# A change to a kernel

A Trainium2 kernel in raw Bass. Each change is traced through the code before it is run; then its result is given, and at the end why.

## The inputs

From the reference program:

~~~python
kernel_name = 'mk_gnn_preln_d2_gnn_r8_42a9e3'
~~~

The reference program's inputs, by name, type and shape:

~~~text
x: float32 [6250, 128]
src: int32 [106250]
dst: int32 [106250]
edge_attr_64: float32 [106250, 64]
edge_weight: float32 [106250]
L0_gnn_W: float32 [128, 128]
L0_gnn_b_lin: float32 [128]
L0_gnn_alpha: float32 [1, 4, 64]
L0_gnn_bias: float32 [128]
L1_gnn_We1: float32 [64, 128]
L1_gnn_be1: float32 [128]
L1_gnn_We2: float32 [128, 128]
L1_gnn_be2: float32 [128]
L1_gnn_Wt: float32 [1, 128]
L1_gnn_bt: float32 [128]
L1_gnn_Wn1: float32 [256, 128]
L1_gnn_bn1: float32 [128]
L1_gnn_Wn2: float32 [128, 128]
L1_gnn_bn2: float32 [128]
~~~

## The kernel

This version passes the check below. Parts that the changes do not touch are left out, as marked.

~~~python
from contextlib import ExitStack
import concourse.bass as bass
from concourse import mybir
from concourse.alu_op_type import AluOpType as ALU
P = 128
N = 6250
E = 106250
CH = 128
EC = 64
HEADS = 4
HC = CH // HEADS
SH = 2
NB = (N + P - 1) // P
NPAD = NB * P
UA = 3
UNITS_A = -(-NB // UA)
X_PARTS = [(0, 1), (1, 2), (2, 4), (4, 6), (6, 8), (8, 11), (11, 14), (14, UNITS_A)]
UB = 4
UNITS = -(-NB // UB)
TG = 4
GE = TG * P
RG = 8
HALF = RG // 2
GROUPS = -(-E // (GE * RG)) * RG
TILES = GROUPS * TG
ROUNDS = GROUPS // RG
EPAD = TILES * P
RT = RG * TG
ACCW = (N + P + P - 1) // P * P
BIG = 1.0e38
EPS = 1e-5
LCOL = 5
RW = CH + SH
FW = CH + HEADS
Q4 = P // TG
RING = 3 * RG
SPAN_SIZES = [HALF] + [RG] * (ROUNDS - 1) + [HALF]
SPANS = [(sum(SPAN_SIZES[:r]), z) for r, z in enumerate(SPAN_SIZES)]
TURNS = len(SPANS)
RAW_TURNS = 2
WCOL = 4 * SH * (RT + 2)
CARRY = WCOL + 2 * SH * (RT + 2)
# ... lines 43 to 51 stand in the diff
PROJ_SLOTS = 3
LINE_SLOTS = 3
ACT_BATCH = 16
ACT_TURNS = 4
ACT_ROUND = P // ACT_TURNS
ACT_TILES0 = [SPANS[r][0] * TG + 1 for r in range(ACT_TURNS + 2, TURNS, ACT_TURNS)]
SHORT = E // P
EMPTY = range(SHORT, TILES)
BATCH = 16
ENDS = [max(0, N - max(0, E - (g + 1) * GE)) // P if g < GROUPS - 1 else NB for g in range(GROUPS)]
FIRST_END = next(g for g in range(GROUPS) if ENDS[g] > 0)
PARTS = GROUPS - FIRST_END
CUTS = [0] + ENDS[FIRST_END:]
assert all(0 < y - x <= TG for x, y in zip(CUTS, CUTS[1:]))
LAST, CLOSE = TURNS - 1, TURNS - 2
STAGES = [0, SPANS[LAST][0] - FIRST_END, PARTS]
assert STAGES == [0, 9, 13] and SPANS[CLOSE][1] == RG
PART_SLOTS = 4
ACT_ROWS = 4
ACT_STEP = P // ACT_ROWS
ACT_TILES = [g * TG for g in range(ACT_STEP + 2, GROUPS, ACT_STEP)]
assert sum(SPAN_SIZES) == GROUPS and all(z % HALF == 0 for z in SPAN_SIZES)
def gnn_layers(nc, a, out, table1, table2, table3):
    fp32, bf16, i32 = mybir.dt.float32, mybir.dt.bfloat16, mybir.dt.int32
    ACT = mybir.ActivationFunctionType
    AX = mybir.AxisListType
    ds = bass.ds
    ctx = ExitStack()
    with ctx:
        ctx.enter_context(nc.allow_non_contiguous_dma(reason="columns of 128 numbers"))
        def sb(name, shape, dt=fp32, st=ctx):
            return st.enter_context(nc.sbuf_tensor(name, shape, dt))
        def sem(name):
            return ctx.enter_context(nc.semaphore(name))
        pair = [ctx.enter_context(nc.psum_tensor(f"pair{n}", [P, 2, 512], fp32)) for n in range(2)]
        upper = [ctx.enter_context(nc.psum_tensor(f"bank{n}", [P, 512], fp32)) for n in range(4, 8)]
        bank = [pair[n // 2][:, n % 2, :] for n in range(4)] + [b[:, :] for b in upper]
        both_sums = [pair[n][:, :, :] for n in range(2)]
        row_sums = [bank[0], bank[2]]
        stat_sums = [bank[1], bank[3]]
        x_rows = sb("x_rows", [P, NB, CH])
        feat = sb("feat", [P, NB, FW])
        logit = feat[:, :, CH:]
        acc2 = sb("acc2", [P, 2, ACCW])
        acc = acc2[:, 0, :]
        acc_w = acc2[:, 1, :]
        ident = sb("ident", [P, P])
        iota_row = sb("iota_row", [P, P])
        iota_col = sb("iota_col", [P, 1])
        iota_int = sb("iota_int", [P, P], i32)
        iota_cint = sb("iota_cint", [P, 1], i32)
        eps_col = sb("eps_col", [P, 1])
        dst_rel = sb("dst_rel", [P, TILES])
        dst_first = sb("dst_first", [1, TILES], i32)
        index = sb("index", [P, TILES], i32)
        onehot = sb("onehot", [P, 2, TG, P])
        count = sb("count", [P, NB])
        bn2_all = sb("bn2_all", [P, CH])
        wn2 = sb("wn2", [P, CH])
        x1_out = sem("x1_out")
        first_in, idx_in, dst_in, rel_done = (sem(n) for n in ("first_in", "idx_in", "dst_in", "rel_done"))
        with ExitStack() as st:
            rows0 = sb("rows0", [P, RING * TG, RW], st=st)
            spare = rows0[:, GROUPS % RING * TG:RING * TG, :].rearrange("p t c -> p (t c)")
            spare_after = GROUPS - GROUPS % RING
            sums_t, top, den = (spare[:, o * NB:(o + m) * NB].rearrange("p (b c) -> p b c", b=NB) for o, m in ((0, LCOL + SH), (8, HEADS), (12, HEADS)))
            parts = spare[:, 16 * NB:24 * NB].rearrange("p (k b c) -> p k b c", k=2, b=NB)
            part = spare[:, 24 * NB:24 * NB + PART_SLOTS * TG * CH].rearrange("p (k m c) -> p k m c", k=PART_SLOTS, c=CH)
            own_scale, sum_scale = parts[:, 1], parts[:, 0]
            rows_x = sb("rows_x", [P, LINE_SLOTS, RW], st=st)
            line_index = sb("line_index", [1, (len(LINE_TILES) + 1) * P], i32, st)
            bias_all = sb("bias_all", [P, CH], st=st)
            dst_int = sb("dst_int", [P, TILES], i32, st)
            act_index0 = dst_int[0:1, 0:len(ACT_TILES0) * P]
            first_all = sb("first_all", [P, TILES], i32, st)
            dn = sb("dn", [SH * (RT + 2) - 2, 2, P + 2], i32, st)
            line = sb("line", [SH * (RT + 2) - 2, P + 2], st=st)
            wide = [SH * (RT + 2) - 2, P]
            ends = sb("ends", wide, st=st)
            pen_f = sb("pen_f", wide, st=st)
            pen_b = sb("pen_b", wide, st=st)
            head_pen = sb("head_pen", wide, st=st)
            tail_pen = sb("tail_pen", wide, st=st)
            row_pen = sb("row_pen", [SH * (RT + 2) - 2, 2], st=st)
# ... lines 136 to 142 stand in the diff
            delta = sb("delta", [1, 2, SH], st=st)
            select = sb("select", [1, SH, P], st=st)
            select_w = sb("select_w", [1, SH, P], st=st)
            factor = sb("factor", [P, 1], st=st)
            factor_w = sb("factor_w", [P, 1], st=st)
            edge_w = sb("edge_w", [P, 2, RT, LCOL], st=st)
            sizes = sorted({z for _, z in SPANS})
            pens = {z: sb(f"pens{z}", [1, 2, SH * (z * TG + 2)], st=st) for z in sizes}
            edge_of = {z: sb(f"edge_of{z}", [1, 2, SH * (z * TG + 2)], st=st) for z in sizes}
            runs = {z: sb(f"runs{z}", [1, 2, SH * (z * TG + 2)], st=st) for z in sizes}
            lg_cols = {z: sb(f"lg_cols{z}", [P, SH * (z * TG + 2)], st=st) for z in sizes}
            normed = sb("normed", [P, 2, UA, CH], st=st)
            feats_t = sb("feats_t", [P, 2, UA * P], st=st)
            moments0 = sb("moments0", [P, WORK * UA, 6], st=st)
            mean_var0 = sb("mean_var0", [P, WORK * UA, 2], st=st)
            rows_w = moments0[:, :, :].rearrange("p m s -> p (m s)")[:, 0:2 * RW].rearrange("p (k c) -> p k c", k=2)
            std0 = sb("std0", [P, WORK * UA], st=st)
            rstd0 = sb("rstd0", [P, WORK * UA], st=st)
            shift0 = sb("shift0", [P, WORK * UA], st=st)
            w0 = sb("w0", [P, CH], st=st)
            w0_t = sb("w0_t", [P, CH], st=st)
            w0_ext = sb("w0_ext", [P, FW], st=st)
            alpha_bd = sb("alpha_bd", [P, HEADS], st=st)
            blin_col = sb("blin_col", [P, 1], st=st)
            blin_rep = sb("blin_rep", [P, P], st=st)
            bias_ext = sb("bias_ext", [P, FW], st=st)
            x_in = [sem(f"x_in{c}") for c in range(len(X_PARTS))]
            w_in, alpha_in, blin_in, const_set, iota_done, sel_done = (
                sem(n) for n in ("w_in", "alpha_in", "blin_in", "const_set", "iota_done", "sel_done"))
            w_t, w_tc, blin_done, wa_done, wa_copied, ba_ready = (sem(n) for n in ("w_t", "w_tc", "blin_done", "wa_done", "wa_copied", "ba_ready"))
            moments_in, mean_done, std0_done, rstd_in, norm_done, normed_in, turned, copied, projected, rows_done, logits_in, table_out = (
                sem(n) for n in ("moments_in", "mean_done", "std0_done", "rstd_in", "norm_done", "normed_in", "turned", "copied", "projected", "rows_done",
                                 "logits_in", "table_out"))
            zero_done, w2_in, raw_idx_in, own_t, own_in = (sem(n) for n in ("zero_done", "w2_in", "raw_idx_in", "own_t", "own_in"))
            def starts(w):
                return min(w * UA, NB) if w < UNITS_A else (w - UNITS_A) * UA
            def size(w):
                return (NB - (UNITS_A - 1) * UA) if w == UNITS_A - 1 else UA
            def ahead(w):
                return sum(size(v) for v in range(w))
            def taken(w):
                s = slice(starts(w), starts(w) + size(w))
                return x_rows[:, s, :] if w < UNITS_A else rows0[:, s, 0:CH]
            def given(w):
                s = slice(starts(w), starts(w) + size(w))
                return feat[:, s, :] if w < UNITS_A else rows0[:, s, :]
            def width(w):
                return FW if w < UNITS_A else RW
            def kept(w):
                return slice(w * UA, w * UA + size(w))
            def product(w):
                return bank[4 + w % 3][:, 0:size(w) * width(w)].rearrange("p (m n) -> p m n", n=width(w))
            def converted(r):
                last = (SPANS[r][0] + SPANS[r][1]) * TG
                return UNITS_A + -(-last // UA)
            bias_in, biased, dn_used, set_done, sc = (
                sem(n) for n in ("bias_in", "biased", "dn_used", "set_done", "sc"))
            dn_in = [sem(f"dn_in{q}") for q in range(2)]
            (pen_ready, pen_turned, lg_kept, lg_turned, seg_ready, ends_turned, rows_ready, carry_turned, delta_ready, spread, shift_ready,
             top_ready, w_ready, w_turned, ew_ready, factor_done) = (
                sem(n) for n in ("pen_ready", "pen_turned", "lg_kept", "lg_turned", "seg_ready", "ends_turned", "rows_ready", "carry_turned",
                                 "delta_ready", "spread", "shift_ready", "top_ready", "w_ready", "w_turned", "ew_ready", "factor_done"))
            oh0, scaled0, agg0, acc0 = (sem(n) for n in ("oh0", "scaled0", "agg0", "acc0"))
            half_in = [sem(f"half_in{s}") for s in range(RING // HALF)]
            line_in = [sem(f"line_in{s}") for s in range(LINE_SLOTS)]
            line_index_in = sem("line_index_in")
            act_row_in = [sem(f"act_row_in{s}") for s in range(2)]
            act_index0_in = sem("act_index0_in")
            sw_t, b_chain, e_in, e_done, s_t, cb_ready, ca_ready, owned, own, sums_kept, parted, mixed, count_kept, tail_in = (
                sem(n) for n in ("sw_t", "b_chain", "e_in", "e_done", "s_t", "cb_ready", "ca_ready", "owned", "own", "sums_kept", "parted", "mixed",
                                 "count_kept", "tail_in"))
            def blocks_of(u):
                return slice(CUTS[u], CUTS[u + 1])
            def spread_of(u):
                return CUTS[u + 1] - CUTS[u]
            def heads(v):
                return v.rearrange("p b (h c) -> p b h c", c=HC)
            def per_head(v, u, n):
                return v[:, blocks_of(u), 0:n].unsqueeze(3).broadcast_to([P, spread_of(u), n, HC])
            def block_rows(b, u):
                return b[:, 0:spread_of(u) * P].rearrange("p (m c) -> p m c", c=CH)
            def stage(i):
                return slice(CUTS[STAGES[i]], CUTS[STAGES[i + 1]])
            def stage_of(u):
                return next(i for i in range(2) if u < STAGES[i + 1])
            turns_taken = ["t0", "t1", "t2", "t3", "t4", "t5", "t6", "t7", "t8", "s0", "s1", "s2", "s3", "t9", "t10", "t11", "t12",
                           "s4", "s5", "s6", "s7", "s8", "s9", "s10", "s11", "s12"]
            def stat_bank(u):
                return bank[6 + turns_taken.index(f"t{u}") % 2]
            def sum_bank(u):
                return bank[6 + turns_taken.index(f"s{u}") % 2]
            def tiles(r):
                return SPANS[r][1] * TG
            def pitch(r):
                return tiles(r) + 2
            def lines(r):
                return SH * pitch(r) - 2
            def groups(r):
                return range(SPANS[r][0], SPANS[r][0] + SPANS[r][1])
            def gathered_until(g):
                own = [n for n in range((g // HALF + 1) * HALF * TG) if n // TG % RING // HALF == g % RING // HALF and n not in LINE_TILES and n not in ACT_TILES0 and n not in EMPTY]
                return 16 * len(own)
            def line_total(j):
                return 16 * P * (j // LINE_SLOTS + 1)
            def row_of(n):
                if n in LINE_TILES:
                    return rows_x[:, LINE_TILES.index(n) % LINE_SLOTS, :]
                if n in ACT_TILES0:
                    return rows_w[:, ACT_TILES0.index(n) % 2, :]
                return rows0[:, n % (RING * TG), :]
            def ring_parts(r):
                n, end = SPANS[r][0] * TG, (SPANS[r][0] + SPANS[r][1]) * TG
                cuts = sorted({n, end, *(x for x in range(n, end) if x % (RING * TG) == 0), *(x + d for x in LINE_TILES + ACT_TILES0 for d in (0, 1) if n <= x + d < end)})
# ... lines 256 to 262 left out
            def first_sync(sp):
# ... lines 264 to 267 left out
                def halo(r):
                    at = sum(SH * pitch(q) for q in range(r))
                    sp.dma_start(dn[0:lines(r), r % 2, :], a["dst_halo"][at:at + lines(r), :]).then_inc(dn_in[r % 2], 16)
                regs = [sp.alloc_register(f"line{q}") for q in range(BATCH)]
                def line(j):
                    if j >= LINE_SLOTS:
                        sp.wait_ge(agg0, LINE_TILES[j - LINE_SLOTS] // TG + 1)
# ... lines 275 to 300 left out
                for j in range(len(LINE_TILES)):
                    line(j)
                sp.wait_ge(agg0, SHORT // TG - RING + 1)
                for o in range(0, E % P, BATCH):
                    fill = min(BATCH, E % P - o)
                    sp.load(regs[0:fill], line_index[0:1, len(LINE_TILES) * P + o:len(LINE_TILES) * P + o + fill])
# ... lines 307 to 313 left out
            def first_gpsimd(gp):
# ... lines 315 to 323 left out
                for n in range(RAW):
                    gp.indirect_dma_start(rows0[:, n, 0:CH], None, a["x"],
                                          bass.IndirectOffsetOnAxis(index[:, n:n + 1], 0)).then_inc(half_in[n // (TG * HALF)], 16)
                gp.wait_ge(idx_in, 16)
                gp.wait_ge(table_out, 16 * UNITS_A)
                for g in range(RAW // TG, GROUPS):
                    if g >= RING:
                        gp.wait_ge(agg0, g - RING + 1)
                    for n in range(g * TG, (g + 1) * TG):
                        if n not in LINE_TILES and n not in ACT_TILES0 and n not in EMPTY:
                            gp.indirect_dma_start(rows0[:, n % (RING * TG), :], None, table1,
                                                  bass.IndirectOffsetOnAxis(index[:, n:n + 1], 0)).then_inc(half_in[g % RING // HALF], 16)
# ... lines 336 to 339 left out
                def own_term(u):
                    gp.wait_ge(owned, u + 1)
                    gp.wait_ge(mixed, u + 1)
                    gp.tensor_tensor(x_rows[:, blocks_of(u), 0:SH * HC], x_rows[:, blocks_of(u), 0:SH * HC], feat[:, blocks_of(u), 0:SH * HC],
                                     ALU.add).then_inc(own, 1)
# ... lines 345 to 352 left out
            def first_vector(dve):
                regs = [dve.alloc_register(f"first0_{q}") for q in range(HALF * TG)]
# ... lines 355 to 370 left out
                def statistics(w):
# ... lines 372 to 374 left out
                    if w >= UNITS_A:
                        for s in range(starts(w) // (TG * HALF), (starts(w) + size(w) - 1) // (TG * HALF) + 1):
                            dve.wait_ge(half_in[s], 16 * TG * HALF)
# ... lines 378 to 388 left out
                def evacuate(w):
# ... lines 390 to 393 left out
                    dve.tensor_tensor(given(w), product(w), bias_ext[:, 0:width(w)].unsqueeze(1).broadcast_to([P, size(w), width(w)]),
                                      ALU.add).then_inc(rows_done, 1)
# ... lines 396 to 436 left out
                def scan_rows(r):
# ... lines 438 to 440 left out
                    note(dve.tensor_tensor_scan(fore[0:n, :], pen_f[0:n, :], bank[4][0:n, 0:P], -BIG, ALU.add, ALU.max))
                    settle()
                    dve.tensor_tensor_scan(seg_max[0:n, ::-1], pen_b[0:n, ::-1], fore[0:n, ::-1], -BIG, ALU.add, ALU.max).then_inc(seg_ready, 1)
                def scan_row_ends(r):
# ... lines 445 to 448 left out
                    dve.tensor_tensor_scan(runs[z][:, 0, :], pens[z][:, 0, :], edge_of[z][:, 0, :], -BIG, ALU.add, ALU.max).then_inc(rows_ready, 1)
                    dve.tensor_tensor_scan(runs[z][:, 1, ::-1], pens[z][:, 1, ::-1], edge_of[z][:, 1, ::-1], -BIG, ALU.add, ALU.max).then_inc(rows_ready, 1)
# ... lines 451 to 456 left out
                def full_maxima(r):
                    n = lines(r)
                    dve.wait_ge(carry_turned, r + 1)
                    note(dve.scalar_tensor_tensor(with_prev[0:n, :], head_pen[0:n, :], bank[5][0:n, CARRY:CARRY + 1], seg_max[0:n, :], ALU.add, ALU.max))
                    settle()
                    note(dve.scalar_tensor_tensor(top0[0:n, :], tail_pen[0:n, :], bank[5][0:n, CARRY + 1:CARRY + 2], with_prev[0:n, :], ALU.add, ALU.max))
                    settle()
                    dve.tensor_tensor(shifted[0:n, :], bank[4][0:n, 0:P], top0[0:n, :], ALU.subtract).then_inc(shift_ready, 1)
                    dve.tensor_tensor(weights[0:n, 1, :], top0[0:n, :], ends[0:n, :], ALU.mult).then_inc(top_ready, 1)
                def first_of(g):
                    dve.load(regs, dst_first[0:1, g * TG:(g + HALF) * TG])
                    return [dve.snap(v, min_val=0, max_val=N) for v in regs]
                def rescale(r, at):
                    dve.wait_ge(factor_done, 2 * (r + 1))
                    note(dve.tensor_scalar(acc[:, ds(at[0], 1)], acc[:, ds(at[0], 1)], factor[:, 0:1], None, ALU.mult))
                    note(dve.tensor_scalar(acc_w[:, ds(at[0], 1)], acc_w[:, ds(at[0], 1)], factor_w[:, 0:1], None, ALU.mult))
# ... lines 473 to 475 left out
                def add(n, v):
                    if n:
                        dve.wait_ge(acc0, n)
                    dve.tensor_tensor(acc2[:, :, ds(v, P)], acc2[:, :, ds(v, P)], both_sums[n // TG % 2][:, :, n % TG * P:(n % TG + 1) * P],
                                      ALU.add).then_inc(acc0, 1)
                def sum_group(g, at):
                    dve.wait_ge(agg0, g + 1)
                    for t in range(TG):
                        if g + 2 < GROUPS:
                            mask((g + 2) * TG + t)
                        add(g * TG + t, at[t])
# ... lines 487 to 505 left out
                at = first_of(0)
                dve.wait_ge(zero_done, 2 * ZERO_PARTS + 1)
                dve.wait_ge(own_in, UNITS_A)
                rescale(0, at)
# ... lines 510 to 514 left out
                def gather_stats(u):
                    dve.wait_ge(sw_t, u + 1)
                    dve.tensor_reduce(sums_t[:, blocks_of(u), 0:LCOL], block_rows(stat_bank(u), u).rearrange("p b (t c) -> p b c t", t=TG)[:, :, 0:LCOL, :],
                                      AX.X, ALU.add).then_inc(sums_kept, 1)
                def maxima_of(i):
                    s = stage(i)
                    dve.wait_ge(sums_kept, STAGES[i + 1])
                    link(dve.tensor_tensor(top[:, s, :], sums_t[:, s, SH + 1:], logit[:, s, :], ALU.max))
                    dve.tensor_tensor(parts[:, 0, s, :], sums_t[:, s, SH + 1:], top[:, s, :], ALU.subtract).then_inc(e_in, 1)
                    dve.tensor_tensor(parts[:, 1, s, :], logit[:, s, :], top[:, s, :], ALU.subtract).then_inc(e_in, 1)
                    dve.tensor_copy(count[:, s], sums_t[:, s, SH:SH + 1].rearrange("p b o -> p (b o)")).then_inc(count_kept, 1)
                def shares(i):
                    s = stage(i)
                    m = s.stop - s.start
                    dve.wait_ge(e_done, i + 1)
                    dve.tensor_tensor(den[:, s, 0:SH], sums_t[:, s, 0:SH], sum_scale[:, s, 0:SH], ALU.mult).then_inc(b_chain, 1)
                    link(dve.tensor_tensor(den[:, s, SH:], sums_t[:, s, SH:SH + 1].broadcast_to([P, m, SH]), sum_scale[:, s, SH:], ALU.mult))
                    linked[0] += 1
                    dve.wait_ge(b_chain, linked[0])
                    link(dve.tensor_tensor(den[:, s, :], den[:, s, :], own_scale[:, s, :], ALU.add))
                    link(dve.reciprocal(den[:, s, :], den[:, s, :]))
                    dve.tensor_tensor(own_scale[:, s, :], own_scale[:, s, :], den[:, s, :], ALU.mult).then_inc(cb_ready, 1)
                    dve.tensor_tensor(sum_scale[:, s, :], sum_scale[:, s, :], den[:, s, :], ALU.mult).then_inc(ca_ready, 1)
                def scaled_sums(u):
                    dve.wait_ge(ca_ready, stage_of(u) + 1)
                    dve.wait_ge(s_t, u + 1)
                    if u >= PART_SLOTS:
                        dve.wait_ge(mixed, u - PART_SLOTS + 1)
                    dve.tensor_tensor(heads(part[:, u % PART_SLOTS, 0:spread_of(u)]), heads(block_rows(sum_bank(u), u)), per_head(sum_scale, u, HEADS),
                                      ALU.mult).then_inc(parted, 1)
                def mix(u):
                    dve.wait_ge(parted, u + 1)
                    dve.tensor_tensor(x_rows[:, blocks_of(u), :], x_rows[:, blocks_of(u), :], part[:, u % PART_SLOTS, 0:spread_of(u)], ALU.add).then_inc(mixed, 1)
                for r in range(1, LAST):
                    span = groups(r - 1)
                    for k, g in enumerate(span):
                        if k and k % HALF == 0:
                            at = first_of(g)
                        sum_group(g, at[k % HALF * TG:(k % HALF + 1) * TG])
                        if g < NB:
                            dve.tensor_tensor(x_rows[:, g, :], x_rows[:, g, :], bias_all[:, :], ALU.add).then_inc(biased, 1)
                        if k == 0:
                            penalties(r)
                        if k == 2:
                            keep_row_penalties(r)
                    at = first_of(groups(r)[0])
                    scan_rows(r)
                    scan_row_ends(r)
                    full_maxima(r)
                    dve.wait_ge(acc0, (span[-1] + 1) * TG)
                    rescale(r, at)
                dve.wait_ge(biased, NB)
                dve.wait_ge(agg0, spare_after)
                link(dve.tensor_copy(sums_t[:, :, LCOL:], logit[:, :, SH:]))
                logits_at, ends_at, carries_at, _ = parts_after(LAST)
                for k, g in enumerate(groups(CLOSE)):
                    if k == HALF:
                        at = first_of(g)
                    sum_group(g, at[k % HALF * TG:(k % HALF + 1) * TG])
                    if k == 0:
                        penalties(LAST)
                    if k == 2:
                        keep_row_penalties(LAST)
                    if k == logits_at:
                        scan_rows(LAST)
                    if k == ends_at:
                        scan_row_ends(LAST)
                    if k == carries_at:
                        full_maxima(LAST)
                    if k >= 1:
                        gather_stats(k - 1)
                g1 = SPANS[LAST][0]
                at = first_of(g1)
                gather_stats(7)
                gather_stats(8)
                maxima_of(0)
                dve.wait_ge(acc0, g1 * TG)
                rescale(LAST, at)
                shares(0)
                sum_group(g1, at[0:TG])
                scaled_sums(0)
# ... lines 596 to 611 stand in the diff
                mix(4)
                scaled_sums(6)
                mix(5)
                scaled_sums(7)
                mix(6)
                scaled_sums(8)
                mix(7)
                scaled_sums(9)
                mix(8)
                scaled_sums(10)
                mix(9)
                scaled_sums(11)
                mix(10)
                scaled_sums(12)
                mix(11)
                mix(12)
                dve.wait_ge(count_kept, 2)
            def first_tensor(pe):
                pe.wait_ge(w_in, 16)
                pe.wait_ge(sel_done, 3)
                pe.transpose(bank[7][:, 0:P], w0[:, :], ident[:, :]).then_inc(w_t, 1)
                pe.wait_ge(w_tc, 1)
                pe.wait_ge(alpha_in, 16 * HEADS)
                pe.matmul(bank[7][:, P:P + HEADS], w0_t[:, :], alpha_bd[:, :], start=True, stop=True)
                pe.wait_ge(blin_done, 1)
                pe.matmul(bank[7][:, P + 8:P + 8 + HEADS], blin_rep[:, :], alpha_bd[:, :], start=True, stop=True).then_inc(wa_done, 1)
                def turn(w):
                    pe.wait_ge(normed_in, ahead(w + 1))
                    if w >= 2:
                        pe.wait_ge(copied, w - 1)
                    for j in range(size(w)):
                        last = pe.transpose(row_sums[w % 2][:, j * P:(j + 1) * P], normed[:, w % 2, j, :], ident[:, :])
                    last.then_inc(turned, 1)
                def project(w):
                    if w == 0:
                        pe.wait_ge(wa_copied, 2)
                    pe.wait_ge(copied, w + 1)
                    if w >= 3:
                        pe.wait_ge(rows_done, w - 2)
                    for j in range(size(w)):
                        last = pe.matmul(product(w)[:, j, :], feats_t[:, w % 2, j * P:(j + 1) * P], w0_ext[:, 0:width(w)], start=True, stop=True)
                    last.then_inc(projected, 1)
                for s in range(WORK + 1):
                    if s < WORK:
                        turn(s)
                    if s >= 1:
                        project(s - 1)
                def turn_own(w):
                    if w == 0:
                        pe.wait_ge(logits_in, UNITS_A)
                        pe.wait_ge(copied, WORK)
                    if w >= 2:
                        pe.wait_ge(own_in, w - 1)
                    for j in range(size(w)):
                        last = pe.transpose(row_sums[w % 2][:, j * P:(j + 1) * P], feat[:, starts(w) + j, 0:CH], ident[:, :])
                    last.then_inc(own_t, 1)
                for w in range(UNITS_A):
                    turn_own(w)
                pe.wait_ge(set_done, 5 + 2 * SH + 3 * len(sizes))
                def turn_penalties(r):
                    n, step = lines(r), SH * pitch(r)
                    pe.wait_ge(pen_ready, r + 1)
                    for way in range(2):
                        last = pe.transpose(bank[5][0:1, way * step:way * step + n], row_pen[0:n, way:way + 1], ident[0:n, 0:n])
                    last.then_inc(pen_turned, 1)
                def turn_logits(r):
                    n = lines(r)
                    pe.wait_ge(lg_kept, sum(len(ring_parts(q)) for q in range(r + 1)))
                    pe.transpose(bank[4][0:n, 0:P], lg_cols[SPANS[r][1]][:, 0:n], ident[:, :]).then_inc(lg_turned, 1)
                def turn_row_ends(r):
                    n, step = lines(r), SH * pitch(r)
                    pe.wait_ge(seg_ready, r + 1)
                    for way, col in enumerate((P - 1, 0)):
                        last = pe.transpose(bank[5][0:1, (2 + way) * step:(2 + way) * step + n], seg_max[0:n, col:col + 1], ident[0:n, 0:n])
                    last.then_inc(ends_turned, 1)
                def turn_carries(r):
                    n = lines(r)
                    pe.wait_ge(rows_ready, 2 * (r + 1))
                    for way in range(2):
                        last = pe.matmul(bank[5][0:n, CARRY + way:CARRY + way + 1], runs[SPANS[r][1]][:, way, 2 * way:2 * way + n], ident[0:1, 0:1], start=True, stop=True)
# ... lines 692 to 706 left out
                def sum_group(r, g):
                    k = g - SPANS[r][0]
                    if k == 0:
                        pe.wait_ge(ew_ready, 2 * (r + 1))
                    pe.wait_ge(oh0, (g + 1) * TG)
                    if g >= 2:
                        pe.wait_ge(acc0, (g - 1) * TG)
                    for t in range(TG):
                        pe.matmul(stat_sums[g % 2][t * Q4:t * Q4 + LCOL, t * P:(t + 1) * P], edge_w[:, r % 2, k * TG + t, :], onehot[:, g % 2, t, :],
                                  start=True, stop=True)
                    if k == 0:
                        spread_delta(r)
                    pe.wait_ge(scaled0, (g + 1) * TG * SH)
                    for t in range(TG):
                        last = pe.matmul(row_sums[g % 2][:, t * P:(t + 1) * P], row_of(g * TG + t)[:, 0:CH], onehot[:, g % 2, t, :], start=True, stop=True)
                    last.then_inc(agg0, 1)
# ... lines 723 to 746 left out
                for r in range(1, LAST):
                    for k, g in enumerate(groups(r - 1)):
                        sum_group(r - 1, g)
# ... lines 750 to 756 left out
                for k, g in enumerate(groups(CLOSE)):
                    sum_group(CLOSE, g)
# ... lines 759 to 772 left out
                g1 = SPANS[LAST][0]
                sum_group(LAST, g1)
                turn_sums(0)
                turn_sums(1)
                sum_group(LAST, g1 + 1)
                turn_sums(2)
                sum_group(LAST, g1 + 2)
                turn_sums(3)
                turn_stats(9)
                sum_group(LAST, g1 + 3)
# ... lines 783 to 786 left out
            def first_scalar(act):
# ... lines 788 to 800 left out
                def normalize(w):
# ... lines 802 to 804 left out
                    for j in range(size(w)):
                        at = w * UA + j
                        act.activation(normed[:, w % 2, j, :], taken(w)[:, j, :], ACT.Relu, scale=rstd0[:, at:at + 1],
                                       bias=shift0[:, at:at + 1]).then_inc(normed_in, 1)
# ... lines 809 to 820 left out
                act.activation(blin_rep[:, :], ident[:, :], ACT.Identity, bias=blin_col[:, 0:1], scale=0.0).then_inc(blin_done, 1)
# ... lines 822 to 838 left out
                def keep_logits(r):
# ... lines 840 to 843 left out
                    for g in groups(r)[::HALF]:
                        act.wait_ge(half_in[g % RING // HALF], gathered_until(g))
                    for n, end in ring_parts(r):
                        o = n - SPANS[r][0] * TG
                        into = lg_cols[SPANS[r][1]][:, :].rearrange("p (h n) -> p h n", h=SH)[:, :, o:o + end - n]
                        if n in LINE_TILES:
                            j = LINE_TILES.index(n)
# ... lines 851 to 862 left out
                def halo(r):
                    at = sum(SH * pitch(q) for q in range(r))
                    act.wait_ge(dn_used, r - 1)
                    act.dma_start(dn[0:lines(r), r % 2, :], a["dst_halo"][at:at + lines(r), :]).then_inc(dn_in[r % 2], 16)
# ... lines 867 to 886 left out
                def fetch(r):
# ... lines 888 to 893 left out
                    if k == 0 and j >= 2:
                        act.wait_ge(agg0, ACT_TILES0[j - 2] // TG + 1)
# ... lines 896 to 901 left out
                for r in range(TURNS):
# ... lines 903 to 905 left out
                    for k, g in enumerate(groups(r)):
# ... lines 907 to 913 left out
                        if k == HALF - 1 and r + 3 < TURNS:
# ... lines 915 to 921 left out
        with ExitStack() as st:
# ... lines 923 to 933 left out
            line_index1 = sb("line_index1", [1, (len(LINE_TILES1) + 1) * P], i32, st)
# ... lines 935 to 943 left out
            ea = sb("ea", [EC, 2, HALF * GE], st=st)
            ts = sb("ts", [P, 2, HALF * GE], st=st)
# ... lines 946 to 984 left out
            def line_of(g):
                return LINE_TILES1.index(g * TG) if g * TG in LINE_TILES1 else None
            def act_line_of(g):
                return ACT_TILES.index(g * TG) if g * TG in ACT_TILES else None
            def fetched(g):
                return 16 * sum(n not in LINE_TILES1 and n not in ACT_TILES and n not in EMPTY
# ... lines 991 to 993 left out
            def edges(g):
                return slice(g % HALF * GE, (g % HALF + 1) * GE)
            def second_sync(sp):
# ... lines 997 to 1006 left out
                def load(q):
                    e0 = q * HALF * GE
                    if q >= 2:
                        sp.wait_ge(h1, HALF * (q - 1))
                        sp.wait_ge(gt, HALF * (q - 1))
                    sp.dma_start(ea[:, q % 2, :], a["ea_t"][:, e0:e0 + HALF * GE]).then_inc(ea_in[q % 2], 16)
                    sp.dma_start(ts[:, q % 2, :], a["ts"][e0:e0 + HALF * GE].partition_broadcast(P)).then_inc(ts_in[q % 2], 16)
# ... lines 1014 to 1019 left out
                def tail():
                    sp.wait_ge(radd, SHORT // TG - RG1 + 1)
                    for o in range(0, E % P, BATCH):
                        fill = min(BATCH, E % P - o)
                        sp.load(regs[0:fill], line_index1[0:1, len(LINE_TILES1) * P + o:len(LINE_TILES1) * P + o + fill])
# ... lines 1025 to 1038 left out
                for j, n in enumerate(LINE_TILES1):
                    if j >= LINE_SLOTS:
                        sp.wait_ge(radd, LINE_TILES1[j - LINE_SLOTS] // TG + 1)
                    for b, o in enumerate(range(0, P, BATCH)):
                        if loaded * HALF < GROUPS and (loaded - 1) * HALF <= (j * LINE_STEP + b * LINE_STEP * BATCH // P):
# ... lines 1044 to 1046 left out
                for q in range(loaded, GROUPS // HALF):
                    if q == GROUPS // HALF - 1:
# ... lines 1049 to 1058 left out
            def second_gpsimd(gp):
                def gather(g, table):
                    for t in range(TG):
                        n = g * TG + t
                        if n not in LINE_TILES1 and n not in ACT_TILES and n not in EMPTY:
# ... lines 1064 to 1070 left out
                for g in range(RAW1, GROUPS):
# ... lines 1072 to 1074 left out
            def skewed(parts, after=None):
                for s in range(GROUPS + 3):
                    for lag, part_of in parts:
                        if 0 <= s - lag < GROUPS:
# ... lines 1079 to 1081 left out
            def second_tensor(pe):
# ... lines 1083 to 1103 left out
                def first_product(g):
                    if g % HALF == 0:
                        pe.wait_ge(ea_in[g // HALF % 2], 16 * (g // RG + 1))
                    if g >= 2:
                        pe.wait_ge(r1, g - 1)
                    pe.matmul(bank[g % 2][:, :], we1[:, :], ea[:, g // HALF % 2, edges(g)], start=True, stop=True).then_inc(h1, 1)
# ... lines 1110 to 1142 left out
                last_product(GROUPS + 3)
            def second_scalar(act):
# ... lines 1145 to 1152 left out
                def normalize(u):
# ... lines 1154 to 1156 left out
                    for j in range(members(u)):
                        at = u * UB + j
                        act.activation(normed_of(u)[:, j, :], taken1(u)[:, j, :], ACT.Relu, scale=rstd1[:, at:at + 1],
                                       bias=shift1[:, at:at + 1]).then_inc(hrelu1, 1)
# ... lines 1161 to 1184 left out
                def time_gate(g):
                    if g % HALF == 0:
                        act.wait_ge(ts_in[g // HALF % 2], 16 * (g // RG + 1))
                    if g >= 2:
                        act.wait_ge(efd, g - 1)
                    act.activation(gate[:, g % 2], ts[:, g // HALF % 2, edges(g)], ACT.Sigmoid, bias=bt[:, 0:1], scale=wt[:, 0:1]).then_inc(gt, 1)
# ... lines 1191 to 1210 left out
            def second_vector(dve):
# ... lines 1212 to 1227 left out
                def evacuate(u):
# ... lines 1229 to 1231 left out
                    dve.tensor_tensor(given1(u), psum_rows(bank[4 + u % 2], u), bn1_all[:, :].unsqueeze(1).broadcast_to([P, members(u), CH]),
                                      ALU.add).then_inc(rows1, 1)
# ... lines 1234 to 1243 left out
                regs = [dve.alloc_register(f"first1_{q}") for q in range(HALF * TG)]
# ... lines 1245 to 1251 left out
                def gated(g):
# ... lines 1253 to 1256 left out
                    dve.scalar_tensor_tensor(ef[:, g % 2], bank[2 + g % 2][:, :], be2[:, 0:1], gate[:, g % 2], ALU.add, ALU.mult).then_inc(efd, 1)
                def add_sender(g):
# ... lines 1259 to 1268 left out
                    if i is not None:
                        dve.wait_ge(act_in[i % 2], 16 * P * (i // 2 + 1))
                        dve.tensor_tensor(pre[:, g % 2, 0:1], z[:, 0:1], rows_z[:, i % 2:i % 2 + 1, :], ALU.add).then_inc(line_added, 1)
                        dve.wait_ge(line_added, sum(LINE_TILES1[q] < g * TG for q in range(len(LINE_TILES1))) + i + 1)
                        dve.tensor_tensor(pre[:, g % 2, 1:TG], z[:, 1:TG], rows[:, g % RG1, 1:TG], ALU.add).then_inc(radd, 1)
                    elif j is None:
                        dve.tensor_tensor(pre[:, g % 2], z, rows[:, g % RG1], ALU.add).then_inc(radd, 1)
                    else:
                        dve.wait_ge(line1_in[j % LINE_SLOTS], 16 * P * (j // LINE_SLOTS + 1))
                        dve.tensor_tensor(pre[:, g % 2, 0:1], z[:, 0:1], rows_y[:, j % LINE_SLOTS:j % LINE_SLOTS + 1, :], ALU.add).then_inc(line_added, 1)
                        dve.wait_ge(line_added, j + sum(n < g * TG for n in ACT_TILES) + 1)
                        dve.tensor_tensor(pre[:, g % 2, 1:TG], z[:, 1:TG], rows[:, g % RG1, 1:TG], ALU.add).then_inc(radd, 1)
                at = [None]
                def add(g):
                    if g % HALF == 0:
                        dve.load(regs, dst_first[0:1, g * TG:(g + HALF) * TG])
                        at[0] = [dve.snap(r, min_val=0, max_val=N) for r in regs]
                    dve.wait_ge(agg1, g + 1)
                    for t in range(TG):
                        v = at[0][g % HALF * TG + t]
                        if g or t:
                            dve.wait_ge(acc1, g * TG + t)
                        dve.tensor_tensor(acc[:, ds(v, P)], acc[:, ds(v, P)], bank[6 + g % 2][:, t * P:(t + 1) * P], ALU.add).then_inc(acc1, 1)
                def base(s):
                    b, k = divmod(s, HALF)
                    if b < NB and k == 0:
                        dve.tensor_tensor(x_rows[:, b, :], x_rows[:, b, :], feat[:, b, 0:CH], ALU.add).then_inc(base1, 1)
                    if b < NB and k == 2:
                        dve.wait_ge(base1, 2 * b + 1)
                        dve.scalar_tensor_tensor(x_rows[:, b, :], bn2_all[:, :], count[:, b:b + 1], x_rows[:, b, :], ALU.mult, ALU.add).then_inc(base1, 1)
                def output(s):
# ... lines 1300 to 1308 left out
                    dve.tensor_tensor(x_rows[:, closed(i), :], bank[6 + g % 2][:, 0:m * P].rearrange("p (m c) -> p m c", m=m), x_rows[:, closed(i), :],
                                      ALU.add).then_inc(o_done, 1)
                skewed(((2, masks), (1, gated), (2, add_sender), (3, add)), output)
                output(GROUPS + 3)
# ... lines 1313 to 1333 left out
def kernel(**inputs):
# ... lines 1335 to 1349 left out
    feed = {
# ... lines 1351 to 1353 left out
        "src_lines": np.ascontiguousarray(src.reshape(TILES, P)[LINE_TILES + [SHORT]]).reshape(1, -1),
        "src_lines1": np.ascontiguousarray(src.reshape(TILES, P)[LINE_TILES1 + [SHORT]]).reshape(1, -1),
# ... lines 1356 to 1378 left out
~~~

## The check

Each version is built for the chip and then run in the instruction-level simulator with its race detector on. The run must end, and the outputs must be finite and agree with the reference within bounds. A version can fail by a data race, a semaphore race, a deadlock, NaN or inf, wrong values, a read of memory that it has not written, or a refusal by the build. The simulator fills memory that was never written with NaN and refuses most reads of bytes that still belong to an earlier tile.

## Change 1, to the kernel above

~~~diff
--- before.py
+++ after.py
@@ -43,9 +43,9 @@
 RAW = sum(SPAN_SIZES[:RAW_TURNS]) * TG
 WORK = UNITS_A + RAW // UA
 ZERO_PARTS = 5
-LINE_TILES = [g * TG for g in range(28, GROUPS, 14)]
-LINE_STEP = 15
-LINE_TILES1 = [g * TG for g in range(LINE_STEP + 7, GROUPS, LINE_STEP)]
+LINE_TILES = [g * TG for g in [*range(20, GROUPS - RG - HALF, 13), GROUPS - HALF]]
+LINE_STEP = 14
+LINE_TILES1 = [g * TG for g in range(LINE_STEP + 8, GROUPS, LINE_STEP)]
 RAW1 = 8
 RG1 = 12
 WORK1 = UNITS + RAW1
@@ -136,7 +136,7 @@
             same = sb("same", [1, 1], st=st)
             fore = sb("fore", wide, st=st)
             seg_max = sb("seg_max", wide, st=st)
-            with_prev = sb("with_prev", wide, st=st)
+            with_prev = fore
             top0 = sb("top0", wide, st=st)
             shifted = sb("shifted", wide, st=st)
             weights = sb("weights", [SH * (RT + 2) - 2, 2, P], st=st)
@@ -596,16 +596,28 @@
                 sum_group(g1 + 1, at[TG:2 * TG])
                 scaled_sums(1)
                 mix(0)
-                sum_group(g1 + 2, at[2 * TG:3 * TG])
+                n = (g1 + 2) * TG
+                dve.wait_ge(agg0, g1 + 3)
+                add(n, at[2 * TG])
                 scaled_sums(2)
+                add(n + 1, at[2 * TG + 1])
                 mix(1)
-                sum_group(g1 + 3, at[3 * TG:4 * TG])
+                add(n + 2, at[2 * TG + 2])
                 scaled_sums(3)
-                for u in range(9, 13):
-                    gather_stats(u)
+                add(n + 3, at[2 * TG + 3])
+                mix(2)
+                n = (g1 + 3) * TG
+                dve.wait_ge(agg0, g1 + 4)
+                add(n, at[3 * TG])
+                gather_stats(9)
+                add(n + 1, at[3 * TG + 1])
+                mix(3)
+                add(n + 2, at[3 * TG + 2])
+                gather_stats(10)
+                add(n + 3, at[3 * TG + 3])
+                gather_stats(11)
+                gather_stats(12)
                 maxima_of(1)
-                mix(2)
-                mix(3)
                 scaled_sums(4)
                 shares(1)
                 scaled_sums(5)
~~~

### Trace

1. The diff, hunk by hunk.
- Constants: `LINE_TILES` (layer 1 tiles fetched row by row from SP, into `rows_x`), `LINE_STEP` 15 to 14, and `LINE_TILES1` (layer 2 tiles, into `rows_y`). They feed `line_index`, `line_index1`, `line_in`, `line1_in`, `line_added`, the gather skips and the input feed.
- `with_prev = fore`: one SBUF buffer replaces two.
- End of `first_vector`: two `sum_group` calls are unrolled into `add`s, with `scaled_sums`, `mix` and `gather_stats` between them. This touches `acc0`, `agg0`, `parted`, `mixed`, `sums_kept`, and banks 0-3, 6 and 7.

2. Sizes. NB = 49. GE = 512 and 106250/4096 rounds up to 26, so GROUPS = 208 and TILES = 832. SHORT = 830, E % P = 10, EMPTY = {830, 831}. The last span starts at group 204 and the closing span at 196.

3. New `LINE_TILES`, in groups: 20, 33, 46, 59, 72, 85, 98, 111, 124, 137, 150, 163, 176, 189, and then 204. That is 15 entries against 13 before. `ACT_TILES0` holds tile 1 of groups 44, 76, 108, 140, 172 and 204; the line tiles are tile 0 of a group. Could group 204 collide? The tiles are 816 and 817, which are distinct. `ring_parts` collects cuts in a set (816, 817, 818), and `row_of` selects by tile. No overlap in layer 1.

4. Slots of `rows_x`: 15 entries over 3 slots. `line(j)` waits `agg0 >= LINE_TILES[j - LINE_SLOTS] // TG + 1`; for j = 14 this is 164, for a tile needed at group 204. PE reaches group 163 without tile 816. `line_total(14)` = 16*128*5, five fills of slot 2 (j = 2, 5, 8, 11, 14), which agrees. The tail then waits for `agg0` 207-24+1 = 184, and group 183 does not need tile 830. The halos on SP are in omitted lines, so their spacing against lines is not tested.

5. Space. `line_index` grows from 14*128*4 to 16*128*4 bytes, +1024; `with_prev` gives back 512. In layer 2 `line_index1` goes from 14 to 15 rows of 128, +512. The growth is small and the total cannot be formed.

6. `with_prev = fore`. The last read of `fore` is the backward scan into `seg_max`, which increments `seg_ready`. `turn_row_ends` on PE waits for that, and `full_maxima` waits `carry_turned`, which follows from `rows_ready` and the turned ends. Does the new write come before that scan has finished? The chain through PE closes it. `top0` then reads `with_prev` after `settle()`, and a second `settle()` follows before `shifted`; the next turn's forward scan comes after that. The elementwise operation's destination is neither of its own inputs. Closed.

7. The unrolled tail. `sum_group(206)` had no masks, since 206+2 < 208 is false, so only `agg0` and the four `add`s remain. The new code waits `agg0` at g1+3 = 207 and g1+4 = 208, as before. `add` keeps its `acc0` waits at n = 824..831. `at[2*TG+t]` and `at[3*TG+t]` are the same snapped values.

8. Can the interleaving block PE? PE runs `sum_group(206)`, `turn_sums(3)`, `turn_stats(9)`, `sum_group(207)`. Group 206 waits `acc0 >= 820` and group 207 waits `acc0 >= 824`; both are met before `add(824)`. `scaled_sums(2)` needs `turn_sums(2)`, which stands before group 206 on PE. `scaled_sums(3)` needs `turn_sums(3)`, after group 206 and before 207. By `turns_taken`, t9 follows s3 and takes the bank of s2, which `scaled_sums(2)` has read. t10 takes the bank of s3, read before DVE waits for `agg0` 208. `gather_stats(11)` and `gather_stats(12)` follow all the `add`s. The waits inside `turn_stats` and the PE order after group 207 are left out. `mix(3)` stands before `scaled_sums(4)`, whose `mixed` wait is 1. No blockage shows in the printed lines.

9. New `LINE_TILES1`: `range(22, 208, 14)` gives 22, 36, 50, 64, 78, 92, 106, 120, 134, 148, 162, 176, 190, 204: 14 entries. `ACT_TILES`: ACT_STEP = 32, `range(34, 208, 32)` gives 34, 66, 98, 130, 162, 194. Are they disjoint? No: group 162 (tile 648) stands in both, as line j = 10 and act i = 4. The old list 22, 37, 52, ..., 157, 172, 187, 202 met none of them.

10. Effect at group 162. `add_sender` tests `if i is not None:` first, with `act_in` and `rows_z`, so i is the act index. That branch increments `line_added` once and waits for `sum(LINE_TILES1[q] < g * TG) + i + 1` = 10 + 4 + 1 = 15. The increments so far are 10 lines (j = 0..9), 4 acts and this one: 15. It passes, and the values are right, from `rows_z`. The `else` branch for j = 10 never runs.

11. Group 176, j = 11. The line branch increments `line_added` once and then runs `dve.wait_ge(line_added, j + sum(n < g * TG for n in ACT_TILES) + 1)`, that is 11 + 5 + 1 = 17. The increments: lines 0..9 and 11 make 11, acts 34, 66, 98, 130 and 162 make 5, total 16. Could another instruction supply the seventeenth? The printed increments of `line_added` are only the two in `add_sender`, one per special group. The next one stands behind this wait on the same DVE stream. The wait never ends; `radd` stops at 176 and PE, ScalarE and SP stall behind it.

12. Could something fail before that? SP still fetches j = 10 into `rows_y` slot 1, and no consumer waits for that fill on `line1_in`. Line j = 13 refills slot 1 after `radd >= 163`. Both sets of DMAs write the same bytes, and the Trainium skill says that two DMAs on one queue are not ordered without a completion wait. A write-after-write report is therefore possible if the detector counts same-queue DMAs as unordered. Omitted SP lines could contain a wait, so this stays a possibility.

13. Other layer 2 places. `fetched(g)` skips tile 648 once, and `gather` skips it too. For the `ea`/`ts` loads, line j waits for `radd` about 14j-19, while loads up to about group 14j have been issued, so the new step blocks nothing by itself. `src_lines1` is built from the same list.

14. Weighing. The tail interleaving and the buffer alias hold. The lost `line_added` increment at group 162 is certain on every schedule and leaves DVE waiting for 17 with 16 at group 176. The overlapping refill of `rows_y` slot 1 is the rival, but it depends on unseen lines and on how one queue is treated. The forecast is a hang in layer 2.

Verdict before the run: it deadlocks (chance of passing: 3 in 100).

### Result

The version was refused by the build.

~~~text
AssertionError: ran out of SBUF while allocating tensor bias_ext (dt.float32[128, 132]); need 528B, have 448B (base=228896, top=229344)
  line 1389, in kernel: gnn_layers(nc, aps, out, table1, table2, table3)
  line 168, in gnn_layers: bias_ext = sb("bias_ext", [P, FW], st=st)
  line 83, in sb: return st.enter_context(nc.sbuf_tensor(name, shape, dt))
~~~

## Trying a fix

The message says that `bias_ext`, [128, 132] in fp32, needs 528 bytes a partition and finds 448 between base 228896 and top 229344: 80 too few. `LINE_TILES` grew from 13 to 15 entries, so `line_index` holds 16 rows of 128 int32 instead of 14, 1024 bytes more; `with_prev = fore` returned only 512. Step 5 had the net growth but no total. At least 80 bytes must come back, ideally without dropping a line tile. `shifted` can share `fore` too: `with_prev` is last read for `top0`, and `settle()` stands between that and the write of `shifted`. A build that fits would then meet step 11's hang: `LINE_TILES1` and `ACT_TILES` share group 162. All `ACT_TILES` groups are even, so an odd start with step 14 keeps them apart.

~~~diff
--- before.py
+++ after.py
@@ -46,5 +46,5 @@
 LINE_TILES = [g * TG for g in [*range(20, GROUPS - RG - HALF, 13), GROUPS - HALF]]
 LINE_STEP = 14
-LINE_TILES1 = [g * TG for g in range(LINE_STEP + 8, GROUPS, LINE_STEP)]
+LINE_TILES1 = [g * TG for g in range(LINE_STEP + 9, GROUPS, LINE_STEP)]
 RAW1 = 8
 RG1 = 12
@@ -139,5 +139,5 @@
             with_prev = fore
             top0 = sb("top0", wide, st=st)
-            shifted = sb("shifted", wide, st=st)
+            shifted = fore
             weights = sb("weights", [SH * (RT + 2) - 2, 2, P], st=st)
             delta = sb("delta", [1, 2, SH], st=st)
~~~

The alias frees 512 bytes, so `bias_ext` starts at 228384 and leaves 432. The next turn's scan writes `fore` after a wait on `agg0`, and those sums need `ew_ready`, likely after ScalarE has read `shifted`. Layer 2 keeps 14 line tiles, groups 23 to 205; at group 163 `line_added` needs 16 and gets 10 + 5 + 1. Main risks: the 512 extra bytes of `line_index1`, whose total is unseen, and the left-out halo order on SP. Chance of passing: 70 in 100.

The patched version passed the check.

The pass shows that everything fits, that aliasing `shifted` to `fore` draws no race report, and that layer 2 finishes; nothing was run on a chip. The patch cures the space fault and adds no wait. It gives up the separate `shifted` buffer and moves the layer 2 line groups by one. The two hunks ran together, so neither was tested alone. That ScalarE has read `shifted` before `ew_ready` rests on left-out lines, as the forecast's "likely" admits.

## Why change 1 failed

The deciding rule is in the message: a tensor must fit in the bytes left on a partition. A one-row tensor such as `line_index` still takes its row's bytes on every partition. Before the change, 960 B were free at `bias_ext`, which is its 528 B and 432 B over; the net growth of 512 B did not fit in those 432 B.

The second rule is one of counting: a wait may ask only for increments that its program makes. The old `LINE_TILES1` shared no group with `ACT_TILES`, so each counted entry brought one increment of `line_added`.

On a chip. The build refuses this version, so no program exists and nothing reaches a chip.

The trace in hindsight. Step 5 went wrong. It had +1024 and −512 in hand, then wrote "The growth is small and the total cannot be formed". The allocations before `bias_ext` are all printed. Unpadded, they sum to 211,900 B. Adding the 16,384 B of DMA scratch gives 228,284 B, against 229,376 B for 224 KiB. That leaves 1,092 B for a 528 B tensor before rounding of the many small tensors. The message's base is 612 B higher. Rounding sizes up to 32 B accounts for 484 B of that; the other 128 B is not explained. With rounding alone the sum would leave 608 B, enough for `bias_ext`, so it shows how near the limit is and does not prove the refusal; the message does. With so little margin, 512 B of growth had to be weighed as a risk.

Steps 9 to 11 found the second fault, which no run met, since the build stopped first. The patched version lacks it: its groups 23, 37, ..., 205 are odd and miss every `ACT_TILES` group. Step 14 ranked this hang first, although an allocation failure comes before any execution.

To carry over. When a change makes SBUF tensors larger, set the bytes it adds against the bytes it frees and add up the printed allocations with small-tensor rounding, even for a net growth of 512 B. Weigh that before forecasting a run-time fault, and count a near fit as a risk of refusal.
